# A change to a kernel

A Trainium2 kernel in raw Bass. Each change is traced through the code before it is run; then its result is given, and at the end why.

## The inputs

From the reference program:

~~~python
kernel_name = 'mk_vit_tower_d2_tok_img256_r4_b7e58d'
~~~

The reference program's inputs, by name, type and shape:

~~~text
x: float32 [8, 3, 128, 128]
L0_tok_Wp: float32 [768, 64]
L0_tok_bp: float32 [64]
L0_tok_W1: float32 [2, 64]
L0_tok_b1: float32 [64]
L0_tok_W2: float32 [64, 64]
L0_tok_b2: float32 [64]
L0_attn_gamma: float32 [64]
L0_attn_beta: float32 [64]
L0_attn_Wq: float32 [64, 256]
L0_attn_Wk: float32 [64, 256]
L0_attn_Wv: float32 [64, 256]
L0_attn_Wg: float32 [64, 256]
L0_attn_bg: float32 [256]
L0_attn_Wo: float32 [256, 64]
L0_attn_bo: float32 [64]
L0_ffn_Wr: float32 [64, 64]
L0_ffn_br: float32 [64]
L0_ffn_W1: float32 [64, 64, 128]
L0_ffn_b1: float32 [64, 128]
L0_ffn_W2: float32 [64, 128, 64]
L0_ffn_b2: float32 [64, 64]
L1_attn_W1: float32 [64, 64]
L1_attn_W2: float32 [64, 64]
L1_attn_bias: float32 [64]
L1_attn_memory_weights: float32 [41, 64]
L1_ffn_route_id: int32 [64]
L1_ffn_Wi: float32 [128, 64]
L1_ffn_bi: float32 [128]
L1_ffn_Wr: float32 [2, 16, 128, 128]
L1_ffn_br: float32 [2, 16, 128]
L1_ffn_Ws: float32 [2, 1, 128, 128]
L1_ffn_bs: float32 [2, 1, 128]
L1_ffn_Wo: float32 [64, 128]
L1_ffn_bo: float32 [64]
~~~

## The kernel

This version passes the check below.

~~~python
from contextlib import ExitStack
import concourse.bass as bass
from concourse import mybir
F32 = mybir.dt.float32
F32R = mybir.dt.float32r
BF16 = mybir.dt.bfloat16
I32 = mybir.dt.int32
U32 = mybir.dt.uint32
ALU = mybir.AluOpType
ACT = mybir.ActivationFunctionType
AX = mybir.AxisListType
P = 128
B, CH, IMG, PATCH = 8, 3, 128, 16
NP = IMG // PATCH
T = NP * NP
N = B * T
J = N // P
TJ = T // J
D = 64
HEADS, HC = 8, 32
E, HID = 64, 128
TAPS = 40
PAIRS = TAPS // 2 + 1
NL, NE = 2, 16
EPS = 1e-5
SCALE = 1.0 / (HC ** 0.5) / (T ** 0.5)
KP = CH * PATCH
POS = dict(grid=(3, N), pos_w1=(3, D))
EARLY = dict(ident=(P, P), fold=(P, D), pos_w2=(D + 2, D), gamma=(P, 1), beta=(P, 1),
             bg=(P, HEADS), expert_no=(P, E), off_head=(D, D), part_no=(P, 1), bo_row=(P, D))
LATE = dict(route=(P, T), wr=(D + 1, E), b1_t=(HID, E), b2e=(E, D), w2c=(P, D), mw_t=(P, PAIRS + 1), w1c=(D, D),
            bias_row=(P, D), wi_t=(D, HID), bi=(HID, 1), bs=(HID, NL), ws=(HID, NL * HID), br=(NE, NL * HID),
            wo2_t=(HID, D), bo2_row=(P, D))
KB = CH * PATCH * PATCH // P
PAIR_BANKS = (3, 5, 6, 4, 1, 7)
RING = len(PAIR_BANKS)
FFN_BANKS = (7, 0)
GATE_STEP = 2
TURN_STEP = 2
PEELED = 2
WARM = (0, 0, 0, 0, 0, 0, 0, 0, 0, 0, 0, 0, 0, 0, 0, 0, 0)
def build_tower(nc, I, out):
    with ExitStack() as ctx:
        def sb(name, shape, dt=F32):
            return ctx.enter_context(nc.sbuf_tensor(name, shape, dt))
        def sem(name):
            return ctx.enter_context(nc.semaphore(name))
        bank = [ctx.enter_context(nc.psum_tensor(f"bank{i}", [P, 512], F32)) for i in range(8)]
        gates_dram = nc.dram_tensor("gates_dram", (E, N), F32, kind="Internal")
        pos_table = sb("pos_table", [3, N + D])
        early = sb("early", [P, sum(c for _, c in EARLY.values())])
        late = sb("late", [P, sum(c for _, c in LATE.values())])
        def part(tile, table, name):
            at = 0
            for n, (rows, cols) in table.items():
                if n == name:
                    return tile[0:rows, at:at + cols]
                at += cols
        ident = part(early, EARLY, "ident")
        fold = part(early, EARLY, "fold")
        grid = part(pos_table, POS, "grid")
        pos_w1 = part(pos_table, POS, "pos_w1")
        pos_w2 = part(early, EARLY, "pos_w2")
        gamma = part(early, EARLY, "gamma")
        beta = part(early, EARLY, "beta")
        bg = part(early, EARLY, "bg")
        expert_no = part(early, EARLY, "expert_no")
        off_head = part(early, EARLY, "off_head")
        part_no = part(early, EARLY, "part_no")[0:NE]
        bo_row = part(early, EARLY, "bo_row")
        route = part(late, LATE, "route").bitcast(I32)
        wr = part(late, LATE, "wr")
        b1_t = part(late, LATE, "b1_t")
        b2e = part(late, LATE, "b2e")
        w2c = part(late, LATE, "w2c")
        mw_t = part(late, LATE, "mw_t")
        w1c = part(late, LATE, "w1c")
        bias_row = part(late, LATE, "bias_row")
        wi_t = part(late, LATE, "wi_t")
        bi = part(late, LATE, "bi")
        bs = part(late, LATE, "bs")
        ws = part(late, LATE, "ws")
        br = part(late, LATE, "br").rearrange("e (l o) -> e l o", l=NL)
        wo2_t = part(late, LATE, "wo2_t")
        bo2_row = part(late, LATE, "bo2_row")
        wide = sb("wide", [P, 8 * N])
        patches = wide[:, 0:KB * N].rearrange("p (k n) -> p k n", k=KB)
        wp = sb("wp", [P, KB, D])
        zeros = sb("zeros", [P, N], BF16)
        pos_hid = sb("pos_hid", [D + 2, N])
        room = sb("room", [P, 5 * TJ * D])
        emb_half = room[:, 9 * N:10 * N]
        h0b = sb("h0b", [P, J, D])
        h1 = sb("h1", [P, J, D])
        h2b = sb("h2b", [P, J, D])
        h3b = sb("h3b", [P, J, D])
        h4 = sb("h4", [P, J, D])
        stats = sb("stats", [P, J, 6])
        mean_var = sb("mean_var", [P, J, 2])
        std = sb("std", [P, J])
        rstd = sb("rstd", [P, J])
        eps = sb("eps", [P, 2])
        table_turn = sb("table_turn", [P, 2])
        centred = sb("centred", [P, J, D])
        xn = sb("xn", [P, J, D])
        mn_t = sb("mn_t", [P, 2, P])
        neg_bg = sb("neg_bg", [P, HEADS])
        w_qkvg = sb("w_qkvg", [P, 4, HEADS, D])
        q4 = room[:, 0 * N:2 * N].rearrange("p (l h b) -> p l h b", l=TJ, h=HEADS)
        k4 = room[:, 2 * N:4 * N].rearrange("p (l h b) -> p l h b", l=TJ, h=HEADS)
        v4 = room[:, 4 * N:6 * N].rearrange("p (l h b) -> p l h b", l=TJ, h=HEADS)
        gexp = sb("gexp", [P, HEADS, TJ, B])
        g4 = sb("g4", [P, HEADS, TJ, B])
        vt = room[0:D, 6 * N:10 * N].rearrange("p (l c) -> p l c", l=TJ)
        sm = sb("sm", [D, D])
        sm_max = sb("sm_max", [D, 1])
        sm_bias = sb("sm_bias", [D, 1])
        sm_exp = sb("sm_exp", [D, D])
        sm_sum = sb("sm_sum", [D, 1])
        sm_rec = sb("sm_rec", [D, 1])
        att = sb("att", [D, D])
        att_t = sb("att_t", [D, D])
        o4 = gexp
        wo_diag = sb("wo_diag", [P, HEADS, J * D])
        x2_one = sb("x2_one", [D + 1, N])
        x_ab = sb("x_ab", [P, 2, N], F32R)
        w1_raw = sb("w1_raw", [P, E // 2, HID])
        w1_hl = sb("w1_hl", [P, E, HID], F32R)
        w2e = sb("w2e", [HID, E, D])
        top8 = sb("top8", [P, J, 8])
        top_i = sb("top_i", [P, J, 8], U32)
        top_f = sb("top_f", [P, 2, J])
        gap = sb("gap", [P, J])
        gap_exp = sb("gap_exp", [P, J])
        gate_sum = sb("gate_sum", [P, J])
        gate = sb("gate", [P, 2, J])
        chosen = sb("chosen", [P, 2, J, E])
        comb = sb("comb", [P, J, E])
        gates_sb = room[:, 0:RING * N].rearrange("p (i n) -> p i n", i=RING)
        c_t = room[0:D, 9 * N:10 * N]
        hb = wide[:, 0:4 * N].rearrange("p (u n) -> p u n", u=4)
        prod = wide[:, 4 * N:6 * N].rearrange("p (i n) -> p i n", i=2)
        half = sb("half", [P, N])
        mw_rel = sb("mw_rel", [P, PAIRS])
        wc = sb("wc", [P, PAIRS, D])
        w_total = sb("w_total", [D, D])
        xp = sb("xp", [P, B + N])
        total = sb("total", [D, B])
        route_f = sb("route_f", [P, NP, B])
        route_x = sb("route_x", [P, N])
        mask_t = sb("mask_t", [NE, N])
        wr_t = w1_raw
        ws_t = sb("ws_t", [HID, NL, HID])
        x4_t = room[0:D, 8 * N:9 * N]
        hf = wide[:, 4 * N:7 * N].rearrange("p (l n) -> p l n", l=NL + 1)
        hm = wide[:, 0:4 * N].rearrange("p (u n) -> p u n", u=4)
        dma = {n: sem("dma_" + n) for n in ("pos", "early", "late", "wp", "qkvg", "wo", "w2e", "wr_t", "gates_out", "out")}
        dma_x = [sem(f"dma_x{k}") for k in range(KB // 2)]
        dma_gates = [sem(f"dma_gates{u}") for u in range(RING)]
        dma_w1 = [sem(f"dma_w1_{k}") for k in range(8)]
        zeroed = sem("zeroed")
        pool_step = sem("pool_step")
        dve_step = sem("dve_step")
        act_step = sem("act_step")
        pos_made = sem("pos_made")
        pos_relu = sem("pos_relu")
        emb_made = sem("emb_made")
        emb_kept = sem("emb_kept")
        tok_made = sem("tok_made")
        var_ready = sem("var_ready")
        std_ready = sem("std_ready")
        x_norm = sem("x_norm")
        x1_turned = sem("x1_turned")
        mn_a = sem("mn_a")
        mn_b = sem("mn_b")
        proj_made = sem("proj_made")
        proj_act = sem("proj_act")
        score_made = sem("score_made")
        vt_made = sem("vt_made")
        vt_act = sem("vt_act")
        vt_dve = sem("vt_dve")
        sm_bias_ready = sem("sm_bias_ready")
        sm_exp_ready = sem("sm_exp_ready")
        att_ready = sem("att_ready")
        att_turned = sem("att_turned")
        att_t_ready = sem("att_t_ready")
        o_made = sem("o_made")
        o_gated = sem("o_gated")
        h1_made = sem("h1_made")
        x2_turned = sem("x2_turned")
        x2_kept = sem("x2_kept")
        x_split = sem("x_split")
        x_high = sem("x_high")
        ws_kept = sem("ws_kept")
        logit_made = sem("logit_made")
        table_step = sem("table_step")
        gap_ready = sem("gap_ready")
        gap_exp_ready = sem("gap_exp_ready")
        comb_ready = sem("comb_ready")
        c_turned = sem("c_turned")
        c_kept = sem("c_kept")
        w1_split = sem("w1_split")
        h_made = sem("h_made")
        h_relu = sem("h_relu")
        out_made = sem("out_made")
        prod_ready = sem("prod_ready")
        acc_ready = sem("acc_ready")
        logits_read = sem("logits_read")
        t3_made = sem("t3_made")
        x3_turned = sem("x3_turned")
        xp_top = sem("xp_top")
        xp_low = sem("xp_low")
        total_ready = sem("total_ready")
        wc_ready = sem("wc_ready")
        conv_made = sem("conv_made")
        conv_kept = sem("conv_kept")
        t4_made = sem("t4_made")
        x4_turned = sem("x4_turned")
        x4_kept = sem("x4_kept")
        mask_ready = sem("mask_ready")
        ffn_made = sem("ffn_made")
        ffn_relu = sem("ffn_relu")
        hm_ready = sem("hm_ready")
        hm_used = sem("hm_used")
        t5_made = sem("t5_made")
        h4_ready = sem("h4_ready")
        h_kept = sem("h_kept")
        h1_kept = sem("h1_kept")
        block = ctx.enter_context(nc.Block())
        @block.sync
        def _(sp):
            sp.dma_start(wp[:, :, :], I["wp"]).then_inc(dma["wp"], 16)
            for k in range(KB // 2):
                sp.dma_start(patches[:, 2 * k:2 * k + 2, :], I["patches"][:, 2 * k:2 * k + 2, :]).then_inc(dma_x[k], 16)
            sp.dma_start(early[:, :], I["early"]).then_inc(dma["early"], 16)
            sp.dma_start(w_qkvg[:, :, :, :], I["qkvg"]).then_inc(dma["qkvg"], 16)
            def load_w1(k):
                if k >= 4:
                    sp.wait_ge(w1_split, k - 3)
                for r in range(2):
                    sp.dma_start(w1_raw[r * D:(r + 1) * D, (k % 4) * 8:(k % 4 + 1) * 8, :],
                                 I["w1"][:, 8 * k:8 * k + 8, :]).then_inc(dma_w1[k], 16)
            for k in range(4):
                load_w1(k)
            sp.dma_start(wo_diag[:, :, :], I["wo_diag"]).then_inc(dma["wo"], 16)
            sp.dma_start(late[:, :], I["late"]).then_inc(dma["late"], 16)
            sp.dma_start(w2e[:, :, :], I["w2e"]).then_inc(dma["w2e"], 16)
            for k in range(4, 8):
                load_w1(k)
            def spread(i, u, used):
                if used is not None:
                    sp.wait_ge(prod_ready, used)
                sp.dma_start(gates_sb[:, u, :], gates_dram.ap()[bass.ds(i * 2, 2), :].unsqueeze(1).to_broadcast([2, D, N])).then_inc(dma_gates[u], 16)
            sp.wait_ge(c_kept, 1)
            sp.dma_start(gates_dram.ap(), c_t[:, :]).then_inc(dma["gates_out"], 16)
            sp.wait_ge(dma["gates_out"], 16)
            for i in range(RING):
                spread(i, i, None)
            sp.wait_ge(w1_split, 8)
            sp.dma_start(wr_t[:, :, :], I["wr_t"]).then_inc(dma["wr_t"], 16)
            with sp.Fori(1, E // 2 // RING) as g:
                for u in range(RING):
                    spread(g * RING + u, u, g * RING + (u - RING + 1))
            for i in range(E // 2 // RING * RING, E // 2):
                spread(i, i % RING, i - RING + 1)
            sp.wait_ge(h4_ready, 1)
            sp.dma_start(out, h4[:, :, :]).then_inc(dma["out"], 16)
            sp.wait_ge(dma["out"], 16)
        @block.gpsimd
        def _(pool):
            steps = [0]
            def kept(ins):
                steps[0] += 1
                ins.then_inc(pool_step, 1)
                pool.wait_ge(pool_step, steps[0])
            filled = [0]
            def fill(tile, value):
                filled[0] += 1
                nc.gpsimd.memset(tile, value).then_inc(zeroed, 1)
                pool.wait_ge(zeroed, filled[0])
            fill(zeros[:, :], 0.0)
            fill(pos_hid[D:D + 2, :], 1.0)
            fill(eps[:, 0:1], EPS)
            fill(eps[:, 1:2], EPS * EPS)
            fill(x2_one[D:D + 1, :], 1.0)
            fill(xp[D:P, 0:B], 0.0)
            def split_w1(k):
                es = slice(k * E // 8, (k + 1) * E // 8)
                raw = slice((k % 4) * 8, (k % 4 + 1) * 8)
                pool.wait_ge(dma_w1[k], 32)
                kept(nc.gpsimd.tensor_scalar(w1_hl[:, es, :], w1_raw[:, raw, :], 1.0, 0.0, ALU.mult, ALU.add))
                nc.gpsimd.tensor_tensor(w1_hl[D:P, es, :], w1_raw[D:P, raw, :], w1_hl[D:P, es, :].bitcast(F32),
                                        ALU.subtract).then_inc(w1_split, 1)
                pool.wait_ge(w1_split, k + 1)
            pool.wait_ge(dma["late"], 16)
            kept(nc.gpsimd.tensor_tensor(mw_rel[:, :], mw_t[:, 0:PAIRS], mw_t[:, PAIRS:PAIRS + 1].to_broadcast([P, PAIRS]), ALU.subtract))
            kept(nc.gpsimd.tensor_tensor(wc[:, :, :], mw_rel[:, :].unsqueeze(2).to_broadcast([P, PAIRS, D]),
                                         w2c.unsqueeze(1).to_broadcast([P, PAIRS, D]), ALU.mult))
            kept(nc.gpsimd.tensor_copy(wc[0:D, 0, :], w1c))
            nc.gpsimd.tensor_tensor(w_total[:, :], mw_t[0:D, PAIRS:PAIRS + 1].to_broadcast([D, D]), w2c[0:D],
                                    ALU.mult).then_inc(wc_ready, 1)
            pool.wait_ge(wc_ready, 1)
            for k in range(8):
                split_w1(k)
        @block.scalar
        def _(act):
            A = nc.scalar.activation
            def root(n, scale, which):
                act.wait_ge(var_ready, J * (n + 1))
                A(std[:, :], mean_var[:, :, 1], ACT.Sqrt, bias=eps[:, which:which + 1], scale=scale).then_inc(std_ready, 1)
            def load_table(func, k):
                A(table_turn[:, k:k + 1], eps[:, 0:1], func).then_inc(table_step, 1)
            act.dma_start(pos_table[:, :], I["pos"]).then_inc(dma["pos"], 16)
            act.wait_ge(zeroed, 6)
            load_table(ACT.Sqrt, 0)
            act.wait_ge(pos_made, 1)
            A(pos_hid[0:D, :], bank[3][0:D, :], ACT.Relu).then_inc(pos_relu, 1)
            act.wait_ge(emb_made, 1)
            A(emb_half[:, :], bank[0][:, :], ACT.Copy).then_inc(emb_kept, 1)
            root(0, 1.0 + EPS, 1)
            load_table(ACT.Exp, 1)
            act.wait_ge(x1_turned, 1)
            A(mn_t[:, :, :].rearrange("p q n -> p (q n)"), bank[4][:, 0:2 * P], ACT.Identity, bias=beta, scale=gamma).then_inc(mn_a, 1)
            act.wait_ge(x_norm, 1)
            for h in range(HEADS):
                act.wait_ge(proj_made, 1 + h // 4)
                A(gexp[:, h, :, :].rearrange("p l b -> p (l b)"), bank[6 + h // 4][:, (h % 4) * P:(h % 4 + 1) * P], ACT.Exp,
                  bias=neg_bg[:, h:h + 1], scale=-1.0).then_inc(proj_act, 1)
            for m, dst in enumerate((q4, k4, v4)):
                for r in range(2):
                    act.wait_ge(proj_made, 3 + 2 * m + r)
                    A(dst[:, :, 4 * r:4 * r + 4, :].rearrange("p l h b -> p h l b"),
                      bank[2 * m + r][:, :].rearrange("p (h l b) -> p h l b", h=4, b=B), ACT.Copy).then_inc(proj_act, 1)
            act.wait_ge(sm_bias_ready, 1)
            A(sm_exp[:, :], sm[:, :], ACT.Exp, bias=sm_bias[:, 0:1], scale=SCALE, accum_out=sm_sum[:, 0:1]).then_inc(sm_exp_ready, 1)
            for k in (0, 2):
                act.wait_ge(vt_made, k + 1)
                A(vt[:, 4 * k:4 * k + 4, :].rearrange("p l c -> p (l c)"), bank[1 + k][0:D, :], ACT.Copy).then_inc(vt_act, 1)
            act.wait_ge(table_step, 1)
            load_table(ACT.Sqrt, 0)
            root(1, 1.0, 0)
            act.wait_ge(table_step, 2)
            load_table(ACT.Exp, 1)
            act.wait_ge(x_norm, 2)
            A(h1[:, :, :].rearrange("p j d -> p (j d)"), bank[3][:, 0:J * D], ACT.Copy).then_inc(h1_kept, 1)
            act.wait_ge(x2_turned, 1)
            A(x2_one[0:D, :], bank[4][0:D, :], ACT.Copy).then_inc(x2_kept, 1)
            A(x_ab[0:D, 0, :], bank[4][0:D, :], ACT.Copy).then_inc(x_high, 1)
            act.wait_ge(dma["late"], 16)
            def relu(e, u, pairs_out):
                act.wait_ge(h_made, e + 1)
                if pairs_out is not None:
                    act.wait_ge(out_made, pairs_out)
                A(hb[:, u, :], bank[(0, 2)[u % 2]][:, :], ACT.Relu, bias=b1_t[:, bass.ds(e, 1)]).then_inc(h_relu, 1)
            for e in range(4 * PEELED):
                if e == GATE_STEP:
                    act.wait_ge(gap_ready, 1)
                    A(gap_exp[:, :], gap[:, :], ACT.Exp).then_inc(gap_exp_ready, 1)
                if e == 2 * TURN_STEP + 1:
                    act.wait_ge(c_turned, 1)
                    A(c_t[:, :], bank[1][0:D, :], ACT.Copy).then_inc(c_kept, 1)
                relu(e, e % 4, e // 2 - 1 if e >= 4 else None)
            with act.Fori(PEELED, E // 4) as g:
                for u in range(4):
                    relu(g * 4 + u, u, g * 2 + (u // 2 - 1))
            act.wait_ge(table_step, 3)
            load_table(ACT.Sqrt, 0)
            root(2, 1.0, 0)
            act.wait_ge(x3_turned, 1)
            A(xp[0:D, 0:N], bank[1][0:D, :], ACT.Copy).then_inc(xp_top, 1)
            act.wait_ge(conv_made, 1)
            A(half[:, :], bank[2][:, :], ACT.Copy).then_inc(conv_kept, 1)
            root(3, 1.0, 0)
            act.wait_ge(x4_turned, 1)
            A(x4_t[:, :], bank[5][0:D, :], ACT.Copy).then_inc(x4_kept, 1)
            act.wait_ge(ffn_made, 1)
            A(hf[:, 0, :], bank[6][:, :], ACT.Relu, bias=bi[:, 0:1]).then_inc(ffn_relu, 1)
            for l in range(NL):
                act.wait_ge(hm_used, (l + 1) * NE)
                A(hf[:, l + 1, :], bank[FFN_BANKS[l]][:, :], ACT.Relu, bias=bs[:, l:l + 1]).then_inc(ffn_relu, 1)
        @block.vector
        def _(dve):
            V = nc.vector
            steps = [0]
            def count(ins):
                steps[0] += 1
                ins.then_inc(dve_step, 1)
            def settle():
                dve.wait_ge(dve_step, steps[0])
            def kept(ins):
                count(ins)
                settle()
            def res(b):
                return bank[b][:, 0:J * D].rearrange("p (j d) -> p j d", j=J)
            def keep(n, b, bias, dst):
                V.tensor_tensor(dst[:, :, :], res(b), bias.unsqueeze(1).to_broadcast([P, J, D]), ALU.add).then_inc(h_kept, 1)
            def layer_norm(n, src, dst):
                for j in range(J):
                    count(V.bn_stats(stats[:, j, :], src[:, j, :]))
                settle()
                for j in range(J):
                    V.bn_aggr(mean_var[:, j, :], stats[:, j, :]).then_inc(var_ready, 1)
                dve.wait_ge(var_ready, J * (n + 1))
                kept(V.tensor_tensor(centred[:, :, :], src, mean_var[:, :, 0:1].to_broadcast([P, J, D]), ALU.subtract))
                dve.wait_ge(std_ready, n + 1)
                kept(V.reciprocal(rstd[:, :], std[:, :]))
                V.tensor_tensor(dst, centred[:, :, :], rstd[:, :].unsqueeze(2).to_broadcast([P, J, D]), ALU.mult).then_inc(x_norm, 1)
            dve.wait_ge(dma["early"], 16)
            kept(V.tensor_scalar(neg_bg[:, :], bg, -1.0, None, ALU.mult))
            dve.wait_ge(tok_made, 1)
            layer_norm(0, res(2), xn[:, :, :])
            keep(0, 2, bo_row, h0b)
            dve.wait_ge(proj_act, HEADS)
            kept(V.tensor_scalar(gexp[:, :, :, :], gexp[:, :, :, :], 1.0, None, ALU.add))
            count(V.reciprocal(g4[:, :, :, :], gexp[:, :, :, :]))
            dve.wait_ge(score_made, 1)
            kept(V.tensor_tensor(sm[:, :], bank[0][0:D, 0:D], off_head, ALU.add))
            kept(V.tensor_reduce(sm_max[:, :], sm[:, :], AX.X, ALU.max))
            V.tensor_scalar(sm_bias[:, :], sm_max[:, :], -SCALE, None, ALU.mult).then_inc(sm_bias_ready, 1)
            dve.wait_ge(sm_exp_ready, 1)
            kept(V.reciprocal(sm_rec[:, :], sm_sum[:, :]))
            V.tensor_scalar(att[:, :], sm_exp[:, :], sm_rec[:, 0:1], None, ALU.mult).then_inc(att_ready, 1)
            for k in (1, 3):
                dve.wait_ge(vt_made, k + 1)
                V.tensor_copy(vt[:, 4 * k:4 * k + 4, :].rearrange("p l c -> p (l c)"), bank[1 + k][0:D, :]).then_inc(vt_dve, 1)
            dve.wait_ge(att_turned, 1)
            V.tensor_copy(att_t[:, :], bank[0][0:D, D:2 * D]).then_inc(att_t_ready, 1)
            for k in range(2):
                dve.wait_ge(o_made, k + 1)
                ls = slice(8 * k, 8 * k + 8)
                V.tensor_tensor(o4[:, :, ls, :], bank[(7, 1)[k]][:, :].rearrange("p (l h b) -> p h l b", h=HEADS, b=B),
                                g4[:, :, ls, :], ALU.mult).then_inc(o_gated, 1)
            dve.wait_ge(h1_made, 1)
            dve.wait_ge(x1_turned, 1)
            layer_norm(1, res(3), xn[:, :, :])
            dve.wait_ge(x2_turned, 1)
            kept(V.tensor_copy(x_ab[D:P, 1, :], bank[4][D:P, :]))
            V.tensor_tensor(x_ab[D:P, 0, :], bank[4][D:P, :], x_ab[D:P, 1, :].bitcast(F32), ALU.subtract).then_inc(x_split, 1)
            dve.wait_ge(x2_kept, 1)
            dve.wait_ge(x_high, 1)
            V.tensor_tensor(x_ab[0:D, 1, :], x2_one[0:D, :], x_ab[0:D, 0, :].bitcast(F32), ALU.subtract).then_inc(x_split, 1)
            dve.wait_ge(logit_made, 1)
            for j in range(J):
                count(V.max(top8[:, j, :], bank[7][:, j * E:(j + 1) * E]))
            settle()
            V.tensor_tensor(gap[:, :], top8[:, :, 1], top8[:, :, 0], ALU.subtract).then_inc(gap_ready, 1)
            for j in range(J):
                V.max_index(top_i[:, j, :], top8[:, j, :], bank[7][:, j * E:(j + 1) * E]).then_inc(logits_read, 1)
            dve.wait_ge(logits_read, J)
            kept(V.tensor_copy(top_f[:, :, :].rearrange("p k j -> p j k"), top_i[:, :, 0:2]))
            kept(V.tensor_tensor(chosen[:, :, :, :], top_f[:, :, :].unsqueeze(3).to_broadcast([P, 2, J, E]),
                                 expert_no.unsqueeze(1).unsqueeze(1).to_broadcast([P, 2, J, E]), ALU.is_equal))
            dve.wait_ge(gap_exp_ready, 1)
            kept(V.tensor_scalar(gate_sum[:, :], gap_exp[:, :], 1.0, None, ALU.add))
            kept(V.reciprocal(gate[:, 0, :], gate_sum[:, :]))
            kept(V.tensor_tensor(gate[:, 1, :], gate[:, 0, :], gap_exp[:, :], ALU.mult))
            kept(V.tensor_tensor(chosen[:, :, :, :], chosen[:, :, :, :], gate[:, :, :].unsqueeze(3).to_broadcast([P, 2, J, E]), ALU.mult))
            V.tensor_tensor(comb[:, :, :], chosen[:, 0, :, :], chosen[:, 1, :, :], ALU.add).then_inc(comb_ready, 1)
            def gated(i, u, times, k):
                dve.wait_ge(out_made, i + 1)
                dve.wait_ge(dma_gates[u], times * 16)
                V.tensor_tensor(prod[:, k, :], bank[PAIR_BANKS[u]][:, :], gates_sb[:, u, :], ALU.mult).then_inc(prod_ready, 1)
            def summed(i, k):
                dve.wait_ge(prod_ready, i + 1)
                dve.wait_ge(acc_ready, i)
                V.tensor_tensor(half[:, :], half[:, :], prod[:, k, :], ALU.add).then_inc(acc_ready, 1)
            gated(0, 0, 1, 0)
            dve.wait_ge(prod_ready, 1)
            V.tensor_copy(half[:, :], prod[:, 0, :]).then_inc(acc_ready, 1)
            for i in range(1, RING):
                gated(i, i, 1, i % 2)
                summed(i, i % 2)
            with dve.Fori(1, E // 2 // RING) as g:
                for u in range(RING):
                    gated(g * RING + u, u, g + 1, u % 2)
                    summed(g * RING + u, u % 2)
            for i in range(E // 2 // RING * RING, E // 2):
                gated(i, i % RING, i // RING + 1, i % 2)
                if i < E // 2 - 1:
                    summed(i, i % 2)
            dve.wait_ge(t3_made, 1)
            layer_norm(2, res(0), xn[:, :, :])
            keep(2, 0, bias_row, h2b)
            dve.wait_ge(x3_turned, 1)
            V.tensor_copy(xp[D:P, B:B + N], bank[1][D:P, :]).then_inc(xp_low, 1)
            dve.wait_ge(xp_top, 1)
            V.tensor_reduce(total[:, :], xp[0:D, 0:N].rearrange("p (t b) -> p b t", b=B), AX.X, ALU.add).then_inc(total_ready, 1)
            dve.wait_ge(dma["late"], 16)
            kept(V.tensor_copy(route_f[:, :, :], route.rearrange("p (b y) -> p y b", b=B)))
            kept(V.tensor_copy(route_x[:, :].rearrange("p (y x b) -> p y x b", y=NP, b=B),
                               route_f[:, :, :].unsqueeze(2).to_broadcast([P, NP, NP, B])))
            V.tensor_scalar(mask_t[:, :], route_x[0:NE, :], part_no, None, ALU.is_equal).then_inc(mask_ready, 1)
            V.tensor_tensor(ws_t[:, :, :], ws.rearrange("p (l o) -> p l o", l=NL), ident.unsqueeze(1).to_broadcast([P, NL, P]),
                            ALU.add).then_inc(ws_kept, 1)
            dve.wait_ge(t4_made, 1)
            layer_norm(3, res(3), xn[:, :, :])
            keep(3, 3, bo2_row, h3b)
            for l in range(NL):
                dve.wait_ge(ffn_relu, l + 1)
                for e in range(NE):
                    n = l * NE + e
                    if n >= 4:
                        dve.wait_ge(hm_used, n - 3)
                    V.scalar_tensor_tensor(hm[:, n % 4, :], route_x[:, :], float(e), hf[:, l, :], ALU.is_equal, ALU.mult).then_inc(hm_ready, 1)
            dve.wait_ge(t5_made, 1)
            V.tensor_copy(h4[:, :, :], res(1)).then_inc(h4_ready, 1)
        @block.tensor
        def _(pe):
            mm = nc.tensor.matmul
            def keep_warm(n, b=5):
                for _ in range(n):
                    mm(bank[b][:, :], zeros[:, 0:P], zeros[:, :], start=True, stop=True)
            def turn_twice(dst, made):
                for j in range(J):
                    for r in range(2):
                        last = mm(bank[dst][r * D:(r + 1) * D, j * P:(j + 1) * P], xn[:, j, :], ident, start=True, stop=True)
                last.then_inc(made, 1)
            pe.wait_ge(zeroed, 1)
            keep_warm(WARM[0])
            pe.wait_ge(dma["wp"], 16)
            for k in range(KB):
                if k == 2:
                    pe.wait_ge(dma["pos"], 16)
                    mm(bank[3][0:D, :], pos_w1, grid, start=True, stop=True).then_inc(pos_made, 1)
                if k % 2 == 0:
                    pe.wait_ge(dma_x[k // 2], 16)
                r = k % 2
                last = mm(bank[0][r * D:(r + 1) * D, :], wp[:, k, :], patches[:, k, :], start=(k < 2), stop=(k >= KB - 2))
            last.then_inc(emb_made, 1)
            pe.wait_ge(dma["early"], 16)
            pe.wait_ge(pos_relu, 1)
            pe.wait_ge(zeroed, 2)
            keep_warm(WARM[1])
            pe.wait_ge(emb_kept, 1)
            for j in range(J):
                dst = bank[2][:, j * D:(j + 1) * D]
                mm(dst, pos_hid[:, j * P:(j + 1) * P], pos_w2, start=True, stop=False)
                last = mm(dst, emb_half[:, j * P:(j + 1) * P], fold, start=False, stop=True)
            last.then_inc(tok_made, 1)
            keep_warm(WARM[2])
            pe.wait_ge(x_norm, 1)
            for q in range(2):
                last = nc.tensor.transpose(bank[4][:, q * P:(q + 1) * P], xn[:, 2 * q:2 * q + 2, :].rearrange("p r d -> p (r d)"), ident)
            last.then_inc(x1_turned, 1)
            keep_warm(WARM[3])
            pe.wait_ge(dma["qkvg"], 16)
            pe.wait_ge(mn_a, 1)
            for n, m in enumerate((3, 0, 1, 2)):
                if n == 2:
                    pe.wait_ge(h_kept, 1)
                for h in range(HEADS):
                    for q in range(2):
                        last = mm(bank[2 * m + h // 4][q * D:(q + 1) * D, (h % 4) * P:(h % 4 + 1) * P],
                                  w_qkvg[:, m, h, :], mn_t[:, q, :], start=True, stop=True)
                    if h % 4 == 3:
                        last.then_inc(proj_made, 1)
            pe.wait_ge(proj_act, HEADS + 4)
            for l in range(TJ):
                last = mm(bank[0][0:D, 0:D], q4[:, l, :, :].rearrange("p h b -> p (h b)"),
                          k4[:, l, :, :].rearrange("p h b -> p (h b)"), start=(l == 0), stop=(l == TJ - 1))
            last.then_inc(score_made, 1)
            pe.wait_ge(proj_act, HEADS + 6)
            for l in range(TJ):
                last = nc.tensor.transpose(bank[1 + l // 4][0:D, (l % 4) * P:(l % 4 + 1) * P],
                                           v4[:, l, :, :].rearrange("p h b -> p (h b)"), ident)
                if l % 4 == 3:
                    last.then_inc(vt_made, 1)
            keep_warm(WARM[4])
            pe.wait_ge(att_ready, 1)
            nc.tensor.transpose(bank[0][0:D, D:2 * D], att[:, :], ident[0:D, 0:D]).then_inc(att_turned, 1)
            keep_warm(WARM[5])
            pe.wait_ge(att_t_ready, 1)
            pe.wait_ge(vt_act, 2)
            pe.wait_ge(vt_dve, 2)
            for l in range(TJ):
                last = mm(bank[(7, 1)[l // 8]][:, (l % 8) * D:(l % 8 + 1) * D], vt[:, l, :], att_t[:, :], start=True, stop=True)
                if l % 8 == 7:
                    last.then_inc(o_made, 1)
            def open_with(dst, kept_h):
                mm(bank[dst][:, 0:J * D], ident, kept_h[:, :, :].rearrange("p j d -> p (j d)"), start=True, stop=False)
            open_with(3, h0b)
            pe.wait_ge(dma["wo"], 16)
            keep_warm(WARM[6])
            pe.wait_ge(o_gated, 2)
            for h in range(HEADS):
                last = mm(bank[3][:, 0:J * D], o4[:, h, :, :].rearrange("p l b -> p (l b)"), wo_diag[:, h, :],
                          start=False, stop=(h == HEADS - 1))
            last.then_inc(h1_made, 1)
            keep_warm(WARM[7])
            pe.wait_ge(x_norm, 2)
            turn_twice(4, x2_turned)
            pe.wait_ge(dma["late"], 16)
            keep_warm(WARM[8])
            pe.wait_ge(x2_kept, 1)
            for j in range(J):
                last = mm(bank[7][:, j * E:(j + 1) * E], x2_one[:, j * P:(j + 1) * P], wr, start=True, stop=True)
            last.then_inc(logit_made, 1)
            keep_warm(WARM[9])
            pe.wait_ge(h1_kept, 1)
            pe.wait_ge(x_high, 1)
            pe.wait_ge(x_split, 1)
            def first_layer(e):
                if e % 8 == 0:
                    pe.wait_ge(w1_split, e // 8 + 1)
                if e >= 2:
                    pe.wait_ge(h_relu, e - 1)
                mm(bank[(0, 2)[e % 2]][:, :], w1_hl[:, e, :], x_ab[:, 0, :], start=True, stop=False)
                if e == 0:
                    pe.wait_ge(x_split, 2)
                mm(bank[(0, 2)[e % 2]][:, :], w1_hl[:, e, :], x_ab[:, 1, :], start=False, stop=True).then_inc(h_made, 1)
            def second_layer(i):
                pe.wait_ge(h_relu, 2 * i + 2)
                if i >= RING:
                    pe.wait_ge(prod_ready, i - RING + 1)
                for k in range(2):
                    e = 2 * i + k
                    last = mm(bank[PAIR_BANKS[i % RING]][k * D:(k + 1) * D, :], w2e[:, e, :], hb[:, e % 4, :], start=True, stop=True)
                last.then_inc(out_made, 1)
            pe.wait_ge(dma["w2e"], 16)
            for i in range(E // 2):
                first_layer(2 * i)
                if i == TURN_STEP:
                    pe.wait_ge(comb_ready, 1)
                    for j in range(J):
                        last = nc.tensor.transpose(bank[1][0:D, j * P:(j + 1) * P], comb[:, j, :], ident)
                    last.then_inc(c_turned, 1)
                first_layer(2 * i + 1)
                if i == TURN_STEP + 1:
                    pe.wait_ge(c_kept, 1)
                    pe.wait_ge(logits_read, J)
                if i >= 1:
                    second_layer(i - 1)
            second_layer(E // 2 - 1)
            pe.wait_ge(h_relu, E)
            open_with(0, h1)
            for j in range(J):
                mm(bank[0][:, j * D:(j + 1) * D], c_t[:, j * P:(j + 1) * P], b2e, start=False, stop=False)
            def fold_rows(dst, src, last_part, made=None):
                for j in range(J):
                    last = mm(bank[dst][:, j * D:(j + 1) * D], src[:, j * P:(j + 1) * P], fold, start=False, stop=last_part and j == J - 1)
                if last_part:
                    last.then_inc(made, 1)
            keep_warm(WARM[10], 2)
            pe.wait_ge(acc_ready, E // 2 - 1)
            fold_rows(0, half, False)
            pe.wait_ge(prod_ready, E // 2)
            fold_rows(0, prod[:, 1, :], True, t3_made)
            keep_warm(WARM[11])
            pe.wait_ge(x_norm, 3)
            turn_twice(1, x3_turned)
            keep_warm(WARM[12])
            pe.wait_ge(wc_ready, 1)
            pe.wait_ge(xp_top, 1)
            pe.wait_ge(xp_low, 1)
            for i in range(PAIRS):
                r, lag = i % 2, 2 * i * B
                k = P if i < PAIRS - 1 else D
                if i == 1:
                    pe.wait_ge(total_ready, 1)
                    mm(bank[2][D:P, :].rearrange("p (t b) -> p t b", b=B), w_total[:, :],
                       total[:, :].unsqueeze(1).to_broadcast([D, T, B]), start=True, stop=False)
                last = mm(bank[2][r * D:(r + 1) * D, lag:N], wc[0:k, i, :], xp[0:k, 0:N - lag], start=(i == 0), stop=(i >= PAIRS - 2))
            last.then_inc(conv_made, 1)
            pe.wait_ge(h_kept, 2)
            open_with(3, h2b)
            keep_warm(WARM[13])
            pe.wait_ge(conv_kept, 1)
            fold_rows(3, half, True, t4_made)
            pe.wait_ge(mask_ready, 1)
            for l in range(NL):
                mm(bank[FFN_BANKS[l]][:, :], br[:, l, :], mask_t[:, :], start=True, stop=False)
            keep_warm(WARM[14], 2)
            pe.wait_ge(x_norm, 4)
            for j in range(J):
                last = nc.tensor.transpose(bank[5][0:D, j * P:(j + 1) * P], xn[:, j, :], ident)
            last.then_inc(x4_turned, 1)
            keep_warm(WARM[15], 2)
            pe.wait_ge(x4_kept, 1)
            mm(bank[6][:, :], wi_t, x4_t[:, :], start=True, stop=True).then_inc(ffn_made, 1)
            pe.wait_ge(dma["wr_t"], 16)
            pe.wait_ge(ws_kept, 1)
            for l in range(NL):
                acc = bank[FFN_BANKS[l]][:, :]
                keep_warm(WARM[16], 2)
                pe.wait_ge(ffn_relu, l + 1)
                mm(acc, ws_t[:, l, :], hf[:, l, :], start=False, stop=False)
                for e in range(NE):
                    n = l * NE + e
                    pe.wait_ge(hm_ready, n + 1)
                    last = mm(acc, wr_t[:, n, :], hm[:, n % 4, :], start=False, stop=(e == NE - 1))
                    last.then_inc(hm_used, 1)
            pe.wait_ge(h_kept, 3)
            open_with(1, h3b)
            pe.wait_ge(ffn_relu, NL + 1)
            for j in range(J):
                last = mm(bank[1][:, j * D:(j + 1) * D], hf[:, NL, j * P:(j + 1) * P], wo2_t, start=False, stop=(j == J - 1))
            last.then_inc(t5_made, 1)
def table(names, rows, height=P):
    import numpy as np
    wide = np.zeros((height, sum(c for _, c in names.values())), np.float32)
    at = 0
    for name, (r, c) in names.items():
        wide[0:r, at:at + c] = rows[name]
        at += c
    return wide
def laid_out(x, w):
    import numpy as np
    def twice(a):
        return np.concatenate([a, a])
    def every_row(a, r=P):
        return np.broadcast_to(a.reshape(1, -1), (r, a.size))
    head = np.arange(D) // B
    t = np.arange(N) // B
    last = np.float32(NP - 1)
    c = dict(ident=np.eye(P, dtype=np.float32), fold=twice(np.eye(D, dtype=np.float32)),
             expert_no=every_row(np.arange(E, dtype=np.float32)), part_no=np.arange(P, dtype=np.float32)[:, None],
             off_head=np.where(head[:, None] == head[None, :], 0.0, -1e30).astype(np.float32),
             grid=np.stack([(t // NP).astype(np.float32) / last, (t % NP).astype(np.float32) / last, np.ones(N, np.float32)]))
    c["pos_w1"] = np.concatenate([w["L0_tok_W1"], w["L0_tok_b1"][None]])
    c["pos_w2"] = np.concatenate([w["L0_tok_W2"], w["L0_tok_b2"][None], w["L0_tok_bp"][None]])
    c["gamma"] = twice(w["L0_attn_gamma"])[:, None]
    c["beta"] = twice(w["L0_attn_beta"])[:, None]
    c["bg"] = np.concatenate([w["L0_attn_bg"].reshape(HEADS, HC).T] * J)
    c["bo_row"] = every_row(w["L0_attn_bo"])
    c["route"] = every_row(w["L1_ffn_route_id"]).view(np.float32)
    c["wr"] = np.concatenate([w["L0_ffn_Wr"], w["L0_ffn_br"][None]])
    c["b1_t"] = w["L0_ffn_b1"].T
    c["b2e"] = w["L0_ffn_b2"]
    c["w2c"] = twice(w["L1_attn_W2"])
    mw = w["L1_attn_memory_weights"]
    taps = np.zeros((PAIRS + 1, 2, D), np.float32)
    taps[0:PAIRS - 1] = mw[0:TAPS].reshape(PAIRS - 1, 2, D)
    taps[PAIRS - 1, 0] = mw[TAPS]
    taps[PAIRS, :] = mw[0]
    c["mw_t"] = taps.reshape(PAIRS + 1, P).T
    c["w1c"] = w["L1_attn_W1"]
    c["bias_row"] = every_row(w["L1_attn_bias"])
    c["wi_t"] = w["L1_ffn_Wi"].T
    c["bi"] = w["L1_ffn_bi"][:, None]
    c["bs"] = w["L1_ffn_bs"][:, 0].T
    c["ws"] = w["L1_ffn_Ws"][:, 0].transpose(2, 0, 1).reshape(HID, NL * HID)
    c["br"] = w["L1_ffn_br"].transpose(1, 0, 2).reshape(NE, NL * HID)
    c["wo2_t"] = w["L1_ffn_Wo"].T
    c["bo2_row"] = every_row(w["L1_ffn_bo"])
    qkvg = np.zeros((2, D, 4, HEADS, 2, HC), np.float32)
    for m, n in enumerate("qkvg"):
        for r in range(2):
            qkvg[r, :, m, :, r, :] = w["L0_attn_W" + n].reshape(D, HEADS, HC)
    wo = np.zeros((J, HC, HEADS, J, D), np.float32)
    for j in range(J):
        wo[j, :, :, j, :] = w["L0_attn_Wo"].reshape(HEADS, HC, D).transpose(1, 0, 2)
    patches = x.reshape(B, CH, NP, PATCH, NP, PATCH).transpose(1, 3, 5, 2, 4, 0).reshape(KB, P, N)
    return dict(
        pos=table(POS, c, 3), early=table(EARLY, c), late=table(LATE, c),
        patches=patches.transpose(1, 0, 2), wp=w["L0_tok_Wp"].reshape(KB, P, D).transpose(1, 0, 2),
        qkvg=qkvg.reshape(P, 4, HEADS, D), wo_diag=wo.reshape(P, HEADS, J * D),
        w1=w["L0_ffn_W1"].transpose(1, 0, 2), w2e=w["L0_ffn_W2"].transpose(1, 0, 2),
        wr_t=w["L1_ffn_Wr"].transpose(3, 0, 1, 2).reshape(HID, NL * NE, HID))
def kernel(**inputs):
    import numpy as _np
    import concourse.bacc as _bacc
    from concourse import mybir as _mybir
    from concourse.bass_utils import run_bass_kernel_spmd as _run
    nc = _bacc.Bacc("TRN2", target_bir_lowering=False, num_devices=1)
    arrays, aps = {}, {}
    inputs = {name: _np.asarray(a) for name, a in inputs.items()}
    for name, a in laid_out(inputs.pop("x"), inputs).items():
        a = _np.ascontiguousarray(a)
        arrays[f"in_{name}"] = a
        aps[name] = nc.dram_tensor(f"in_{name}", a.shape, _mybir.dt.from_np(a.dtype), kind="ExternalInput").ap()
    out = nc.dram_tensor("out", (P, J, D), F32, kind="ExternalOutput").ap()
    build_tower(nc, aps, out)
    r = _run(nc, [arrays], core_ids=[0])
    return r.results[0]["out"].reshape(TJ, B, J, D).transpose(1, 2, 0, 3).reshape(B, T, D)
~~~

## The check

Each version is built for the chip and then run in the instruction-level simulator with its race detector on. The run must end, and the outputs must be finite and agree with the reference within bounds. A version can fail by a data race, a semaphore race, a deadlock, NaN or inf, wrong values, a read of memory that it has not written, or a refusal by the build. The simulator fills memory that was never written with NaN and refuses most reads of bytes that still belong to an earlier tile.

## Change 1, to the kernel above

~~~diff
--- before.py
+++ after.py
@@ -34,6 +34,7 @@
 KB = CH * PATCH * PATCH // P
 PAIR_BANKS = (3, 5, 6, 4, 1, 7)
 RING = len(PAIR_BANKS)
+PE_PAIRS = 12
 FFN_BANKS = (7, 0)
 GATE_STEP = 2
 TURN_STEP = 2
@@ -142,7 +143,8 @@
         prod = wide[:, 4 * N:6 * N].rearrange("p (i n) -> p i n", i=2)
         half = sb("half", [P, N])
         mw_rel = sb("mw_rel", [P, PAIRS])
-        wc = sb("wc", [P, PAIRS, D])
+        wc = sb("wc", [P, PE_PAIRS, D])
+        x_taps = prod
         w_total = sb("w_total", [D, D])
         xp = sb("xp", [P, B + N])
         total = sb("total", [D, B])
@@ -212,6 +214,7 @@
         xp_low = sem("xp_low")
         total_ready = sem("total_ready")
         wc_ready = sem("wc_ready")
+        taps_ready = sem("taps_ready")
         conv_made = sem("conv_made")
         conv_kept = sem("conv_kept")
         t4_made = sem("t4_made")
@@ -294,8 +297,8 @@
                 pool.wait_ge(w1_split, k + 1)
             pool.wait_ge(dma["late"], 16)
             kept(nc.gpsimd.tensor_tensor(mw_rel[:, :], mw_t[:, 0:PAIRS], mw_t[:, PAIRS:PAIRS + 1].to_broadcast([P, PAIRS]), ALU.subtract))
-            kept(nc.gpsimd.tensor_tensor(wc[:, :, :], mw_rel[:, :].unsqueeze(2).to_broadcast([P, PAIRS, D]),
-                                         w2c.unsqueeze(1).to_broadcast([P, PAIRS, D]), ALU.mult))
+            kept(nc.gpsimd.tensor_tensor(wc[:, :, :], mw_rel[:, 0:PE_PAIRS].unsqueeze(2).to_broadcast([P, PE_PAIRS, D]),
+                                         w2c.unsqueeze(1).to_broadcast([P, PE_PAIRS, D]), ALU.mult))
             kept(nc.gpsimd.tensor_copy(wc[0:D, 0, :], w1c))
             nc.gpsimd.tensor_tensor(w_total[:, :], mw_t[0:D, PAIRS:PAIRS + 1].to_broadcast([D, D]), w2c[0:D],
                                     ALU.mult).then_inc(wc_ready, 1)
@@ -456,6 +459,13 @@
             kept(V.tensor_tensor(gate[:, 1, :], gate[:, 0, :], gap_exp[:, :], ALU.mult))
             kept(V.tensor_tensor(chosen[:, :, :, :], chosen[:, :, :, :], gate[:, :, :].unsqueeze(3).to_broadcast([P, 2, J, E]), ALU.mult))
             V.tensor_tensor(comb[:, :, :], chosen[:, 0, :, :], chosen[:, 1, :, :], ALU.add).then_inc(comb_ready, 1)
+            dve.wait_ge(dma["late"], 16)
+            kept(V.tensor_copy(route_f[:, :, :], route.rearrange("p (b y) -> p y b", b=B)))
+            kept(V.tensor_copy(route_x[:, :].rearrange("p (y x b) -> p y x b", y=NP, b=B),
+                               route_f[:, :, :].unsqueeze(2).to_broadcast([P, NP, NP, B])))
+            V.tensor_scalar(mask_t[:, :], route_x[0:NE, :], part_no, None, ALU.is_equal).then_inc(mask_ready, 1)
+            V.tensor_tensor(ws_t[:, :, :], ws.rearrange("p (l o) -> p l o", l=NL), ident.unsqueeze(1).to_broadcast([P, NL, P]),
+                            ALU.add).then_inc(ws_kept, 1)
             def gated(i, u, times, k):
                 dve.wait_ge(out_made, i + 1)
                 dve.wait_ge(dma_gates[u], times * 16)
@@ -485,13 +495,16 @@
             V.tensor_copy(xp[D:P, B:B + N], bank[1][D:P, :]).then_inc(xp_low, 1)
             dve.wait_ge(xp_top, 1)
             V.tensor_reduce(total[:, :], xp[0:D, 0:N].rearrange("p (t b) -> p b t", b=B), AX.X, ALU.add).then_inc(total_ready, 1)
-            dve.wait_ge(dma["late"], 16)
-            kept(V.tensor_copy(route_f[:, :, :], route.rearrange("p (b y) -> p y b", b=B)))
-            kept(V.tensor_copy(route_x[:, :].rearrange("p (y x b) -> p y x b", y=NP, b=B),
-                               route_f[:, :, :].unsqueeze(2).to_broadcast([P, NP, NP, B])))
-            V.tensor_scalar(mask_t[:, :], route_x[0:NE, :], part_no, None, ALU.is_equal).then_inc(mask_ready, 1)
-            V.tensor_tensor(ws_t[:, :, :], ws.rearrange("p (l o) -> p l o", l=NL), ident.unsqueeze(1).to_broadcast([P, NL, P]),
-                            ALU.add).then_inc(ws_kept, 1)
+            dve.wait_ge(wc_ready, 1)
+            for i in range(PE_PAIRS, PAIRS):
+                rows, lag, r = P if i < PAIRS - 1 else D, 2 * i * B, i % 2
+                sums = x_taps[0:rows, r, lag:N]
+                if i < PE_PAIRS + 2:
+                    V.tensor_scalar(sums, xp[0:rows, 0:N - lag], mw_rel[0:rows, i:i + 1], None, ALU.mult).then_inc(taps_ready, 1)
+                else:
+                    dve.wait_ge(taps_ready, i - PE_PAIRS - 1)
+                    V.scalar_tensor_tensor(sums, xp[0:rows, 0:N - lag], mw_rel[0:rows, i:i + 1], sums, ALU.mult,
+                                           ALU.add).then_inc(taps_ready, 1)
             dve.wait_ge(t4_made, 1)
             layer_norm(3, res(3), xn[:, :, :])
             keep(3, 3, bo2_row, h3b)
@@ -652,14 +665,17 @@
             pe.wait_ge(wc_ready, 1)
             pe.wait_ge(xp_top, 1)
             pe.wait_ge(xp_low, 1)
-            for i in range(PAIRS):
+            for i in range(PE_PAIRS):
                 r, lag = i % 2, 2 * i * B
-                k = P if i < PAIRS - 1 else D
                 if i == 1:
                     pe.wait_ge(total_ready, 1)
                     mm(bank[2][D:P, :].rearrange("p (t b) -> p t b", b=B), w_total[:, :],
                        total[:, :].unsqueeze(1).to_broadcast([D, T, B]), start=True, stop=False)
-                last = mm(bank[2][r * D:(r + 1) * D, lag:N], wc[0:k, i, :], xp[0:k, 0:N - lag], start=(i == 0), stop=(i >= PAIRS - 2))
+                mm(bank[2][r * D:(r + 1) * D, lag:N], wc[:, i, :], xp[:, 0:N - lag], start=(i == 0), stop=False)
+            pe.wait_ge(taps_ready, PAIRS - PE_PAIRS)
+            for i in (PE_PAIRS, PE_PAIRS + 1):
+                r, lag = i % 2, 2 * i * B
+                last = mm(bank[2][r * D:(r + 1) * D, lag:N], w2c, x_taps[:, r, lag:N], start=False, stop=True)
             last.then_inc(conv_made, 1)
             pe.wait_ge(h_kept, 2)
             open_with(3, h2b)
~~~

### Trace

1. The diff, hunk by hunk.
- Constant `PE_PAIRS = 12` is added; `PAIRS` stays 21 and `TAPS` 40.
- `wc` shrinks from [128, 21, 64] to [128, 12, 64]; `x_taps = prod` is a new name for `wide[:, 4N:6N]`.
- Semaphore `taps_ready` is added.
- Pool builds `wc` from `mw_rel[:, 0:12]` only.
- The DVE block that makes `route_f`, `route_x`, `mask_t` and `ws_t` moves from after `total` to just after `comb`.
- DVE gets nine new instructions, i = 12..20, which read `xp` and `mw_rel` and write `x_taps`, each incrementing `taps_ready`.
- PE runs pairs 0..11 with `wc`, waits `taps_ready` for 9, then issues two matmuls with `w2c` and `x_taps` into bank 2.

2. `wc` and its shape. Pool writes all 12 slots, then overwrites `wc[0:D, 0, :]` with `w1c`, then increments `wc_ready`. PE reads `wc[:, i, :]` for i = 0..11 after `pe.wait_ge(wc_ready, 1)`. No index reaches 12. `mw_rel` is still written over all 21 columns, so columns 12..20 exist for DVE. SBUF use falls by 9 * 64 * 4 = 2304 bytes per partition.

3. Is the arithmetic the same? The old term for pair i is the sum over p of `mw_rel[p,i] * w2c[p,d] * xp[p,n]`, placed at column lag + n. The new one forms `mw_rel * xp` at columns lag..511 of `x_taps` and contracts with `w2c`.
- i = 12: lag 192, r = 0, writes `x_taps[:, 0, 192:512]`. 
- i = 13: lag 208, r = 1, writes `x_taps[:, 1, 208:512]`. 
- i = 14: lag 224, inside the columns that i = 12 wrote. 
- i = 20: lag 320, r = 0, rows 0..63 only, as the old `k = D` did.
The final matmuls read columns 192.. and 208.., exactly what was written. The result agrees, up to fp32 order.

4. Bank 2 flags. The lower half opens at i = 0 with `start=True` over all 512 columns. The upper half opens with the `w_total` matmul, before i = 1. Those are different 32-partition quadrants, and the Trainium skill's PSUM page says that a clearing matmul touches only the quadrants it writes. The last two matmuls add with `start=False` and close with `stop=True`, one per half. ACT reads after `conv_made`, which the second one increments on completion; matmuls complete in order. Nothing wrong in the group.

5. Who still uses the bytes of `prod`? PE reads `prod[:, 1, :]` in the `fold_rows` that increments `t3_made`; DVE passes `dve.wait_ge(t3_made, 1)` before the new code. `prod[:, 0, :]` is last read by `summed(30, 0)`, whose `acc_ready` count of 31 PE awaits before that fold. Afterwards `hf[:, 0, :]` covers `x_taps` slot 0, but ACT writes it after `ffn_made`, downstream of `conv_kept` and so of the PE reads. `hf[:, 1, :]` comes later still. The alias holds.

6. The `taps_ready` counts. DVE is the only incrementer. i = 14 waits for 1 (i = 12 done), i = 15 waits for 2, i = 20 waits for 7 (i = 12..18 done, and i = 18 is the last writer of slot 0). PE waits for 21 - 12 = 9, and nine instructions increment. No cycle: DVE needs `wc_ready` from Pool, which depends only on the late table, and Pool's fills.

7. The moved block. Waits that went with it: `dve.wait_ge(dma["late"], 16)` and two `kept` waits on `dve_step`. In the new place the late wait precedes the first read of `route`; `route_x` is settled before `mask_t` reads it. The later `hm` reads of `route_x` remain covered. `mask_ready` and `ws_kept` are simply reached earlier. Delaying the gated sums by this work does not change any order. What the old place had after `total` is now empty of self-waits, which matters for the neighbours of the new loop.

8. Inputs of the first new instruction, i = 12:
`V.tensor_scalar(sums, xp[0:rows, 0:N - lag], mw_rel[0:rows, i:i + 1], ...)` with rows = 128 and N - lag = 320.
- `mw_rel`: Pool waits on its own `pool_step` after writing it, then increments `wc_ready`; DVE waits on that. Ordered.
- `xp[0:64, 0:320]`: written by ACT, `xp_top`, and DVE has waited for it. Ordered.
- `xp[64:128, 0:8]`: Pool's fill, the sixth `zeroed`; ACT waited for 6 before everything it signalled to DVE. Ordered.
- `xp[64:128, 8:320]`: written by DVE's own `V.tensor_copy(xp[D:P, B:B + N], bank[1][D:P, :]).then_inc(xp_low, 1)`.

9. Which wait on DVE covers that last item? The DVE sequence from the copy on is: copy with `xp_low`, `dve.wait_ge(xp_top, 1)`, `tensor_reduce` over `xp[0:D]`, `dve.wait_ge(wc_ready, 1)`, then i = 12. `xp_top` comes from ACT's copy of the top half and depends on `x3_turned`, not on the DVE copy. `wc_ready` comes from Pool. `xp_low` is waited for only by PE. `total_ready` too is waited for only by PE. So no semaphore path leads from the completion of the copy to i = 12.

10. Could program order close it? The Trainium skill's VectorE page states that the drain between DVE operations does not make a same-engine read-after-write safe, and that a semaphore is the way. It also says that one intervening DVE operation removed the stale values in the measurement, and `tensor_reduce` stands in between. That measured effect on silicon is not a recorded order between the two accesses; a detector that follows semaphores would see none. The old readers of the low half were PE matmuls behind `pe.wait_ge(xp_low, 1)`, so the earlier version never needed a DVE wait there. The rest of the kernel settles its same-engine dependencies explicitly, even `act.wait_ge(table_step, 1)` before rewriting one scratch column. i = 13 has the same gap, since it waits for nothing.

11. Remaining legality. `scalar_tensor_tensor` has both SBUF tensor inputs starting at partition 0 with a [rows, 1] fp32 scalar also at partition 0, so there is no quadrant mismatch. Its in-place output has identical addresses and step to its input. `w2c` as stationary operand is [128, 64] and PE waited for the late table long before. Legal.

12. Weighing. Values, counts, aliasing and PSUM flags hold. The one fault is the DVE read of `xp[64:128, 8:320]` at i = 12, with the like read at i = 13, unordered with DVE's own preceding write of those bytes; it is present on every run. The forecast is a data race reported there, with the remaining doubt being whether the intervening reduce or in-order issue is taken as ordering.

Verdict before the run: it fails with a data race (chance of passing: 7 in 100).

### Result

The version failed with a data race.

~~~text
RaceCondition: Single-core race (core 0)
READ(xp) without proper synchronization with prior op WRITE(xp) which is DVE instruction #135, but this READ is only synchronized with DVE instructions through #133.
Prior Instruction I-628 : DVE TensorCopy wait:S[x3_turned]>=1 out=[dt.float32@xp_set+33288:[[520, 64], [1, 512]]] in=[dt.float32@bank1_set+32768:[[512, 64], [1, 512]]]  update:S[xp_low]++1
Current Instruction I-632 : DVE TensorScalarPtr wait:S[wc_ready]>=1 out=[dt.float32@wide_set+2240:[[4096, 128], [1, 320]]] in=[dt.float32@xp_set:[[520, 128], [1, 320]], dt.float32@mw_rel_set+12:[[21, 128], [1, 1]]] op0=AluOpType.mult reverse0=False op1=AluOpType.bypass reverse1=False apply_transpose=False is_tensor_scalar_addr=False is_scalar_tensor_tensor=False is_tensor_tensor_scan=False negate_second_output=False  update:S[taps_ready]++1
~~~

## Trying a fix

Steps 8 and 9 found this: I-628 is the `xp_low` copy, DVE #135, and I-632 is the i = 12 read, ordered only through #133. DVE has to wait on `xp_low` itself; placed before the loop, one wait covers all nine reads, i = 13 included.

~~~diff
--- before.py
+++ after.py
@@ -497,4 +497,5 @@
             V.tensor_reduce(total[:, :], xp[0:D, 0:N].rearrange("p (t b) -> p b t", b=B), AX.X, ALU.add).then_inc(total_ready, 1)
             dve.wait_ge(wc_ready, 1)
+            dve.wait_ge(xp_low, 1)
             for i in range(PE_PAIRS, PAIRS):
                 rows, lag, r = P if i < PAIRS - 1 else D, 2 * i * B, i % 2
~~~

The copy into `xp[D:P, B:B + N]` is the only incrementer of `xp_low`, so the wait for 1 orders it before i = 12 to 20. The copy precedes the wait and depends on `x3_turned` alone, so no deadlock arises, and the PE wait for the same count is unaffected. The `taps_ready` counts, the `prod` alias and the bank 2 group recount correctly. What remains is a small risk of a fault hidden behind the first. Chance of passing: 93 in 100.

The patched version passed the check.

The pass confirms that waiting for `xp_low` before the loop satisfies the race check, and the check found no second fault behind the first. The patched version was not run on a chip. It cures the fault: the increment rides on the copy itself. The moved block, the nine taps and the `w2c` matmuls all stay. No other place needs mending.

## Why change 1 failed

For the race check, a read needs a wait path from the completion of the write it takes, and even on the same engine a wait or an explicit drain. Before the change only PE read the low half of `xp`, behind `pe.wait_ge(xp_low, 1)`; DVE's own reduce took `xp[0:D]`.

On a chip this pair is probably harmless. The Trainium skill's VectorE page says one intervening DVE operation removed the measured staleness, and the `tensor_reduce` intervenes. By that page's model the reduce is also held, since its output starts in quadrant 0 after the copy's in quadrant 2, so the copy finishes first. That rests on a measurement and a model; not run.

The trace in hindsight. The forecast was right. Step 9 decided it by listing every DVE wait after the copy and finding `xp_low` awaited only by PE; step 8 had isolated the bytes `xp[64:128, 8:320]`. The result settles the doubt in steps 10 and 12: the checker takes neither issue order nor the intervening reduce as ordering. The gap noted for i = 13 is closed in the patched version by the same wait, and its pass agrees with the flags, aliasing and counts found sound in steps 4 to 6.

To carry over. When work moves from PE to DVE, list each operand that DVE itself wrote and check that a wait path leads from that write's completion to the new read, through its own semaphore or through one ordered after it, or that an explicit drain stands between; the wait that PE had does not move with the read, and program order or an intervening DVE compute instruction does not satisfy the race check.
